# A change to a kernel

A Trainium2 kernel in raw Bass. Each change is traced through the code before it is run; then its result is given, and at the end why.

## The inputs

From the reference program:

~~~python
kernel_name = 'mk_adaln_ffn_d1_seqx_r8_f71a4a'
_drawn_inputs = setup_inputs
def setup_inputs(seed: int=0):
    np.random.seed(seed)
    _w = jnp.asarray
    def _rec_inputs():
        import jax
        import jax.numpy as jnp
        _rk = jax.random.key(seed)
        x = -8.015e-05 + 0.9999 * jax.random.normal(jax.random.fold_in(_rk, 1), (128, 32, 256), jnp.float32)
        _lenS = 32 - jax.random.randint(jax.random.fold_in(_rk, 7), (128,), 0, max(1, 32 // 4) + 1, jnp.int32)
        _lenS2 = 32 - jax.random.randint(jax.random.fold_in(_rk, 8), (128,), 0, max(1, 32 // 4) + 1, jnp.int32)
        cond_1024 = 0.00191187 + 0.999416 * jax.random.normal(jax.random.fold_in(_rk, 11), (128, 128), jnp.float32)
        return (x, cond_1024)
    x, cond_1024 = _rec_inputs()
    def _L0_cond_setup():
        import jax, jax.numpy as jnp
        import numpy as np
        B, N, V_DIM, Q_DIM = (32, 100, 256, 128)
        key = jax.random.key(seed)
        k1, k2, k3, k4 = jax.random.split(key, 4)
        v = jax.random.normal(k1, (B, N, V_DIM), dtype=jnp.float32)
        q = jax.random.normal(k2, (B, Q_DIM), dtype=jnp.float32)
        W3 = jax.random.normal(k3, (Q_DIM, V_DIM), dtype=jnp.float32) * (1.0 / np.sqrt(Q_DIM))
        b3 = jnp.zeros((V_DIM,), dtype=jnp.float32)
        W2 = jax.random.normal(k4, (V_DIM, V_DIM), dtype=jnp.float32) * (1.0 / np.sqrt(V_DIM))
        b2 = jnp.zeros((V_DIM,), dtype=jnp.float32)
        return {'v': v, 'q': q, 'W3': W3, 'b3': b3, 'W2': W2, 'b2': b2}
    _L0_cond_all = _L0_cond_setup()
    _L0_cond_in = {k: v for k, v in _L0_cond_all.items() if k in ('W3', 'b3', 'W2', 'b2')}
    del _L0_cond_all
    def _L0_ffn_setup():
        import jax, jax.numpy as jnp
        import numpy as np
        D_MODEL = 256
        HIDDEN = int(2 * D_MODEL * 4 / 3)
        def ternary_quant(w):
            s = jnp.mean(jnp.abs(w))
            q = jnp.clip(jnp.round(w / s), -1.0, 1.0) * s
            return w + jax.lax.stop_gradient(q - w)
        key = jax.random.key(seed)
        k0, k1, k2, k3 = jax.random.split(key, 4)
        x = jax.random.normal(k0, (4, 512, D_MODEL), dtype=jnp.float32)
        std_in = 1.0 / np.sqrt(D_MODEL)
        std_h = 1.0 / np.sqrt(HIDDEN)
        w1 = jax.random.uniform(k1, (HIDDEN, D_MODEL), jnp.float32, -std_in, std_in)
        w3 = jax.random.uniform(k2, (HIDDEN, D_MODEL), jnp.float32, -std_in, std_in)
        w2 = jax.random.uniform(k3, (D_MODEL, HIDDEN), jnp.float32, -std_h, std_h)
        return {'x': x, 'w1': w1, 'w3': w3, 'w2': w2}
    _L0_ffn_all = _L0_ffn_setup()
    _L0_ffn_in = {k: v for k, v in _L0_ffn_all.items() if k in ('w1', 'w3', 'w2')}
    del _L0_ffn_all
    return {'x': x, 'cond_1024': cond_1024, 'L0_cond_W3': _L0_cond_in['W3'], 'L0_cond_b3': _L0_cond_in['b3'], 'L0_cond_W2': _L0_cond_in['W2'], 'L0_cond_b2': _L0_cond_in['b2'], 'L0_ffn_w1': _L0_ffn_in['w1'], 'L0_ffn_w3': _L0_ffn_in['w3'], 'L0_ffn_w2': _L0_ffn_in['w2']}
def setup_inputs(seed=0):
    import zlib
    import numpy as np
    out = dict(_drawn_inputs(seed))
    spreads = {'L0_cond_b3': (0.0, 0.1), 'L0_cond_b2': (0.0, 0.8)}
    factors = {}
    for name, (base, spread) in spreads.items():
        noise = np.random.default_rng([zlib.crc32(name.encode()), seed]).standard_normal(out[name].shape)
        drawn = base * np.exp(spread * noise) if base else spread * noise
        out[name] = jnp.asarray(drawn.astype(out[name].dtype))
    for name, factor in factors.items():
        out[name] = (out[name] * factor).astype(out[name].dtype)
    return out
~~~

## The kernel

This version passes the check below.

~~~python
from contextlib import ExitStack
import concourse.bass as bass
from concourse import mybir
F32 = mybir.dt.float32
F32R = mybir.dt.float32r
BF16 = mybir.dt.bfloat16
ALU = mybir.AluOpType
ACT = mybir.ActivationFunctionType
AX = mybir.AxisListType
P = 128
WARM_UP = 5
BANK = 512
def adaln_ternary_ffn_kernel(nc, x, cond, W3, b3, W2, b2, w1, w3, w2, out):
    B, S, D = x.shape
    Q = cond.shape[1]
    H = w1.shape[0]
    DC = D // P
    HC = H // P
    HR = H - HC * P
    HR2 = 64
    RM = HR2 + HR
    W2_HALF = (HC + 1) // 2
    STEPS = HC + 1
    GT = BANK
    NG = B * S // GT
    TT = GT // P
    HALVES = 2
    NH = NG * HALVES
    HT = GT // HALVES
    HB = HT // S
    HTT = TT // HALVES
    AHEAD = 2
    EARLY = AHEAD * HALVES
    NCT = 4
    W_COUNT = float(H * D)
    assert B == P and Q == P and HR <= HR2 and RM <= P and NG == 8 and HT % S == 0 and DC == 2 and STEPS == 6 and EARLY == 4
    x_v = x.rearrange("b s d -> (b s) d").rearrange("(g t p) d -> g p t d", t=TT, p=P)
    out_v = out.rearrange("b s d -> (b s) d").rearrange("(g t p) d -> g p t d", t=TT, p=P)
    with ExitStack() as ctx:
        def sb(name, shape, dt):
            return ctx.enter_context(nc.sbuf_tensor(name, shape, dt))
        def sem(name):
            return ctx.enter_context(nc.semaphore(name))
        cond_sb = sb("cond_sb", [P, Q], F32)
        b_rows = sb("b_rows", [2 * DC, P], F32)
        condT = sb("condT", [P, B], F32)
        b_cols = sb("b_cols", [P, 2 * DC], F32)
        b3_col = [b_cols[:, c:c + 1] for c in range(DC)]
        b2_col = [b_cols[:, DC + c:DC + c + 1] for c in range(DC)]
        W3_sb = sb("W3_sb", [P, D], F32)
        W2_sb = sb("W2_sb", [P, DC, D], F32)
        qT = sb("qT", [P, NH, DC, HB], F32)
        w1_sb = sb("w1_sb", [P, STEPS, D], F32)
        w3_sb = sb("w3_sb", [P, STEPS, D], F32)
        w2_sb = sb("w2_sb", [P, DC, H], F32)
        w1_t = sb("w1_t", [P, STEPS, D], BF16)
        w3_t = sb("w3_t", [P, STEPS, D], BF16)
        w2_t = sb("w2_t", [P, DC, H], BF16)
        abs_sums = sb("abs_sums", [P, 3], F32)
        scales = sb("scales", [P, 3], F32)
        limits = sb("limits", [P, 3], F32)
        inverse = sb("inverse", [P, 3], F32)
        checked = sb("checked", [P, 3], F32)
        out_scale = sb("out_scale", [P, 1], F32)
        T13 = sb("T13", [P, DC, 2 * HC * P + 2 * HR2], F32R)
        T2 = sb("T2", [P, STEPS, D], F32R)
        ident = sb("ident", [P, P], F32)
        ident16 = sb("ident16", [P, P], BF16)
        ones = sb("ones", [P, P], F32)
        mix = sb("mix", [P, P], F32)
        blank = sb("blank", [P, BANK], BF16)
        warm = sb("warm", [P, 1], F32)
        xo = sb("xo", [P, NG, TT, D], F32)
        sizes = xo[:, NG - 3:NG].rearrange("p g t d -> p (g t d)")
        size_of = [sizes[:, 0:STEPS * D], sizes[:, STEPS * D:2 * STEPS * D], sizes[:, 0:DC * H]]
        vsum = sb("vsum", [P, 2, DC * HB], F32)
        y = sb("y", [P, 2, DC, HT], F32)
        x1 = sb("x1", [P, 2, DC, HT], F32)
        ct = sb("ct", [P, NCT, DC, HT], F32)
        c_hi = sb("c_hi", [P, NG, DC, GT], F32R)
        c_lo = sb("c_lo", [P, NG, DC, GT], F32R)
        silu = sb("silu", [P, 2, GT], F32)
        gf = sb("gf", [P, 3, GT], F32)
        g_hi = [sb(f"g_hi{j}", [P, GT], F32R) for j in range(HC)]
        g_lo = [sb(f"g_lo{j}", [P, GT], F32R) for j in range(HC)]
        g_rest = sb("g_rest", [P, GT], F32R)
        bank = ctx.enter_context(nc.psum_tensor("bank", [P, 8, BANK], F32))
        h1 = [bank[:, 2 * s, :] for s in range(2)]
        h3 = [bank[:, 2 * s + 1, :] for s in range(2)]
        o = [bank[:, 4 + b, :].rearrange("p (t d) -> p t d", t=2) for b in range(TT // 2)]
        o_last = bank[:, 6, 0:D]
        condT_ps = bank[:, 4, 0:B]
        b_cols_ps = bank[:, 3, 0:2 * DC]
        qT_ps = bank[:, 5, 0:DC * B].rearrange("p (c b) -> p c b", c=DC)
        sums_ps = [bank[:, b, 0:1] for b in (4, 5, 4)]
        w13_ps = [bank[:, 2 * k:2 * k + 2, :].bitcast(BF16) for k in (1, 2)]
        w2_ps = [bank[:, 4 + b, :].bitcast(BF16) for b in range(2)]
        def xT_of(n):
            return bank[:, 0 if n < EARLY and n % 2 else 6, :]
        def z_of(n):
            return bank[:, 1 if n < EARLY and n % 2 else 7, :].rearrange("p (c n) -> p c n", c=DC)
        got_cond, got_W3, got_W2, got_b = sem("got_cond"), sem("got_W3"), sem("got_W2"), sem("got_b")
        got_w1, got_w3, got_w2 = sem("got_w1"), sem("got_w3"), sem("got_w2")
        got_half = [sem(f"got_half{n}") for n in range(EARLY)]
        got_group = [sem(f"got_group{g}") for g in range(AHEAD, NG)]
        stored = sem("stored")
        const_ready = sem("const_ready")
        zeroed = sem("zeroed")
        blank_ready, mix_ready = sem("blank_ready"), sem("mix_ready")
        condT_done, condT_copied = sem("condT_done"), sem("condT_copied")
        b_cols_done, b_cols_copied = sem("b_cols_done"), sem("b_cols_copied")
        q_done, q_ready = sem("q_done"), sem("q_ready")
        abs_done, sums_done, limit_done = sem("abs_done"), sem("sums_done"), sem("limit_done")
        scale_step = sem("scale_step")
        ternary_done = sem("ternary_done")
        checked_done = sem("checked_done")
        early_hi_done = sem("early_hi_done")
        wT_done = sem("wT_done")
        T1_copied, T3_copied, T2_copied = sem("T1_copied"), sem("T3_copied"), sem("T2_copied")
        xT_done, vsum_done, y_done, x1_done = sem("xT_done"), sem("vsum_done"), sem("y_done"), sem("x1_done")
        z_done, relu_done, c_hi_done, c_lo_done = sem("z_done"), sem("relu_done"), sem("c_hi_done"), sem("c_lo_done")
        h1_done, h3_done = sem("h1_done"), sem("h3_done")
        silu_done, g_done, g_hi_done, g_lo_done = sem("silu_done"), sem("g_done"), sem("g_hi_done"), sem("g_lo_done")
        o_done = [sem(f"o_done{b}") for b in range(2)]
        o_free = [sem(f"o_free{b}") for b in range(2)]
        block = ctx.enter_context(nc.Block())
        def by_batch(ap):
            return ap.rearrange("p (b s) -> p b s", s=S)
        def flat(ap):
            return ap.rearrange("p c n -> p (c n)")
        def over_sequence(ap):
            return ap.unsqueeze(2).broadcast_to([P, DC * HB, S])
        def half_of(tensor, n):
            return tensor[:, n // HALVES, :, n % HALVES * HT:(n % HALVES + 1) * HT]
        def rows_of(j):
            return slice(0, P) if j < HC else slice(0, HR)
        def half_at(m, at):
            g, j = m // STEPS, m % STEPS
            return (g + AHEAD) * HALVES + at.index(j) if g + AHEAD < NG and j in at else None
        @block.sync
        def _(sp):
            for free in o_free:
                sp.sem_inc(free, 1)
            def load_half(n):
                g, h = n // HALVES, n % HALVES
                sp.dma_start(xo[:, g, h * HTT:(h + 1) * HTT], x_v[g, :, h * HTT:(h + 1) * HTT]).then_inc(got_half[n], 16)
            sp.dma_start(b_rows[0:DC, :], b3.rearrange("(c p) -> c p", p=P)).then_inc(got_b, 16)
            sp.dma_start(b_rows[DC:2 * DC, :], b2.rearrange("(c p) -> c p", p=P)).then_inc(got_b, 16)
            load_half(0)
            sp.dma_start(W2_sb[:], W2.rearrange("(c p) n -> p c n", p=P)).then_inc(got_W2, 16)
            load_half(1)
            load_half(2)
            sp.wait_ge(zeroed, 2)
            sp.dma_start(w1_sb[:, 0:HC, :], w1[0:HC * P, :].rearrange("(j p) d -> p j d", p=P)).then_inc(got_w1, 16)
            sp.dma_start(w1_sb[0:HR, HC, :], w1[HC * P:H, :]).then_inc(got_w1, 16)
            sp.dma_start(w3_sb[:, 0:HC, :], w3[0:HC * P, :].rearrange("(j p) d -> p j d", p=P)).then_inc(got_w3, 16)
            sp.dma_start(w3_sb[0:HR, HC, :], w3[HC * P:H, :]).then_inc(got_w3, 16)
            load_half(3)
            sp.dma_start(w2_sb[:], w2.rearrange("(c p) h -> p c h", p=P)).then_inc(got_w2, 16)
            for g in range(AHEAD, NG):
                if g == NG - 3:
                    sp.wait_ge(ternary_done, 3)
                sp.dma_start(xo[:, g], x_v[g]).then_inc(got_group[g - AHEAD], 16)
            for g in range(NG - 1):
                for b in range(TT // 2):
                    sp.wait_ge(o_free[b], g + 2)
                    sp.dma_start(out_v[g, :, 2 * b:2 * b + 2], xo[:, g, 2 * b:2 * b + 2]).then_inc(stored, 16)
            for b, t0, t1, n in ((0, 0, 2, 1), (1, 2, 3, 1), (1, 3, 4, 2)):
                sp.wait_ge(o_free[b], NG + n)
                sp.dma_start(out_v[NG - 1, :, t0:t1], xo[:, NG - 1, t0:t1]).then_inc(stored, 16)
            sp.wait_ge(stored, 16 * (NG * (TT // 2) + 1))
        @block.gpsimd
        def _(pool):
            nc.gpsimd.memset(ident[:], 0.0).then_inc(const_ready, 1)
            pool.wait_ge(const_ready, 1)
            nc.gpsimd.affine_select(out=ident[:], in_=ident[:], compare_op=ALU.not_equal, fill=1.0, base=0,
                                    pattern=[[-1, P]], channel_multiplier=1).then_inc(const_ready, 1)
            nc.gpsimd.memset(w1_sb[:, HC, :], 0.0).then_inc(zeroed, 1)
            nc.gpsimd.memset(w3_sb[:, HC, :], 0.0).then_inc(zeroed, 1)
            pool.wait_ge(const_ready, 2)
            nc.gpsimd.tensor_copy(ident16[:], ident[:]).then_inc(const_ready, 1)
            nc.gpsimd.memset(ones[:], 1.0).then_inc(const_ready, 1)
            nc.gpsimd.memset(T2[:, HC, :].bitcast(F32), 0.0).then_inc(zeroed, 1)
            nc.gpsimd.memset(g_rest[:].bitcast(F32), 0.0).then_inc(zeroed, 1)
            def scale_by_q(n):
                pool.wait_ge(y_done, n - EARLY + 1)
                pool.wait_ge(z_done, n - 1)
                nc.gpsimd.tensor_tensor(by_batch(flat(x1[:, n % 2])), by_batch(flat(y[:, n % 2])),
                                        over_sequence(flat(qT[:, n])), ALU.mult).then_inc(x1_done, 1)
            def lo_of_c(n):
                if n < EARLY:
                    pool.wait_ge(early_hi_done, n + 1)
                else:
                    pool.wait_ge(c_hi_done, n - EARLY + 1)
                nc.gpsimd.tensor_tensor(half_of(c_lo, n), ct[:, n % NCT], half_of(c_hi, n).bitcast(F32),
                                        ALU.subtract).then_inc(c_lo_done, 1)
            for n in range(EARLY):
                lo_of_c(n)
            pool.wait_ge(q_ready, DC)
            for n in range(EARLY, NH):
                scale_by_q(n)
                lo_of_c(n)
        @block.scalar
        def _(act):
            act.dma_start(cond_sb[:], cond).then_inc(got_cond, 16)
            act.dma_start(W3_sb[:], W3).then_inc(got_W3, 16)
            act.wait_ge(const_ready, 2)
            nc.scalar.activation(warm[:], ident[:, 0:1], ACT.Silu)
            act.wait_ge(condT_done, 1)
            nc.scalar.copy(condT[:], condT_ps).then_inc(condT_copied, 1)
            act.wait_ge(b_cols_copied, 1)
            act.wait_ge(q_done, DC)
            for c in range(DC):
                nc.scalar.activation(qT[:, :, c, :], qT_ps[:, c, :].rearrange("p (h b) -> p h b", b=HB), ACT.Relu,
                                     bias=b3_col[c]).then_inc(q_ready, 1)
            def relu(n):
                act.wait_ge(z_done, n + 1)
                if n >= NCT:
                    act.wait_ge(c_lo_done, n - NCT + 1)
                for c in range(DC):
                    nc.scalar.activation(ct[:, n % NCT, c, :], z_of(n)[:, c, :], ACT.Relu, bias=b2_col[c]
                                         ).then_inc(relu_done, 1)
            def hi_of_c(n):
                act.wait_ge(relu_done, DC * (n + 1))
                nc.scalar.copy(half_of(c_hi, n), ct[:, n % NCT]).then_inc(c_hi_done, 1)
            def abs_sum(k, w_sb, got, count):
                act.wait_ge(got, count)
                nc.scalar.activation(size_of[k], w_sb[:].rearrange("p a b -> p (a b)"),
                                     ACT.Abs, accum_out=abs_sums[:, k:k + 1]).then_inc(abs_done, 1)
            def signs_of_T13(k, copied):
                act.wait_ge(wT_done, k + 1)
                nc.scalar.activation(T13[:, :, k * HC * P:(k + 1) * HC * P], w13_ps[k][:, :, 0:HC * P], ACT.Sign
                                     ).then_inc(copied, 1)
                rest = 2 * HC * P + k * HR2
                nc.scalar.activation(T13[:, :, rest:rest + HR2], w13_ps[k][:, :, HC * P:HC * P + HR2], ACT.Sign
                                     ).then_inc(copied, 1)
            def signs_of_T2():
                act.wait_ge(wT_done, 3)
                act.wait_ge(zeroed, 4)
                nc.scalar.activation(T2[:, 0:W2_HALF, :],
                                     w2_ps[0][:, 0:W2_HALF * D].rearrange("p (j d) -> p j d", d=D), ACT.Sign
                                     ).then_inc(T2_copied, 1)
                nc.scalar.activation(T2[:, W2_HALF:HC, :],
                                     w2_ps[1][:, 0:(HC - W2_HALF) * D].rearrange("p (j d) -> p j d", d=D), ACT.Sign
                                     ).then_inc(T2_copied, 1)
                for row in (0, HR2):
                    nc.scalar.activation(T2[row:row + HR, HC, :],
                                         w2_ps[1][0:HR, (HC - W2_HALF) * D:(STEPS - W2_HALF) * D], ACT.Sign
                                         ).then_inc(T2_copied, 1)
            relu(0)
            abs_sum(0, w1_sb, got_w1, 32)
            relu(1)
            abs_sum(1, w3_sb, got_w3, 32)
            relu(2)
            signs_of_T13(0, T1_copied)
            relu(3)
            signs_of_T13(1, T3_copied)
            def silu_step(m):
                j = m % STEPS
                r = rows_of(j)
                act.wait_ge(h1_done, m + 1)
                if m >= 2:
                    act.wait_ge(g_done, m - 1)
                nc.scalar.activation(silu[r, m % 2, :], h1[j % 2][r], ACT.Silu, scale=checked[r, 0:1]
                                     ).then_inc(silu_done, 1)
            def hi_step(m):
                j = m % STEPS
                act.wait_ge(g_done, m + 1)
                hi = g_hi[j][:] if j < HC else g_rest[0:HR, :]
                nc.scalar.copy(hi, gf[rows_of(j), m % 3, :]).then_inc(g_hi_done, 1)
            act.wait_ge(checked_done, 1)
            silu_step(0)
            for m in range(NG * STEPS):
                if m == 0:
                    act.wait_ge(ternary_done, 1)
                    abs_sum(2, w2_sb, got_w2, 16)
                if m + 1 < NG * STEPS:
                    silu_step(m + 1)
                n = half_at(m, (2, 5))
                if n is not None:
                    relu(n)
                hi_step(m)
                if n is not None:
                    hi_of_c(n)
                if m == 0:
                    signs_of_T2()
        @block.tensor
        def _(pe):
            def bank_of_x_free(n):
                if n >= EARLY:
                    pe.wait_ge(y_done, n - EARLY) if n > EARLY else pe.wait_ge(x1_done, EARLY)
                elif n >= 2:
                    pe.wait_ge(x1_done, n - 1)
            def transpose_x(n):
                pe.wait_ge(got_half[n] if n < EARLY else got_group[n // HALVES - AHEAD], 16)
                bank_of_x_free(n)
                xT = xT_of(n)
                for c in range(DC):
                    for t in range(HTT):
                        col = c * HT + t * P
                        last = pe.transpose(xT[:, col:col + P],
                                            xo[:, n // HALVES, n % HALVES * HTT + t, c * P:(c + 1) * P], ident[:])
                last.then_inc(xT_done, 1)
            def mix_x(n):
                pe.wait_ge(got_half[n], 16)
                bank_of_x_free(n)
                xT = xT_of(n)
                for c in range(DC):
                    for t in range(HTT):
                        col = c * HT + t * P
                        last = pe.matmul(xT[:, col:col + P],
                                         xo[:, n // HALVES, n % HALVES * HTT + t, c * P:(c + 1) * P], mix[:],
                                         start=True, stop=True)
                last.then_inc(xT_done, 1)
            def project_c(n):
                pe.wait_ge(x1_done, n + 1)
                if n >= EARLY:
                    pe.wait_ge(relu_done, DC * n)
                elif n >= 2:
                    pe.wait_ge(relu_done, DC * (n - 1))
                z = z_of(n)
                for c in range(DC):
                    for k in range(DC):
                        last = pe.matmul(z[:, c, :], W2_sb[:, k, c * P:(c + 1) * P], x1[:, n % 2, k, :],
                                         start=(k == 0), stop=(k == DC - 1))
                last.then_inc(z_done, 1)
            def sum_partitions(k):
                pe.wait_ge(abs_done, k + 1)
                pe.matmul(sums_ps[k], ones[:], abs_sums[:, k:k + 1], start=True, stop=True).then_inc(sums_done, 1)
            def transpose_w13(k, w_t):
                pe.wait_ge(ternary_done, k + 1)
                for c in range(DC):
                    for j in range(STEPS):
                        last = pe.transpose(w13_ps[k][:, c, j * P:(j + 1) * P], w_t[:, j, c * P:(c + 1) * P], ident16[:])
                last.then_inc(wT_done, 1)
            def transpose_w2():
                pe.wait_ge(ternary_done, 3)
                pe.wait_ge(T3_copied, 2)
                for j in range(STEPS):
                    rows = P if j < HC else HR
                    for c in range(DC):
                        col = (j % W2_HALF) * D + c * P
                        last = pe.transpose(w2_ps[j // W2_HALF][0:rows, col:col + P], w2_t[:, c, j * P:j * P + rows],
                                            ident16[:])
                last.then_inc(wT_done, 1)
            pe.wait_ge(blank_ready, 1)
            for _ in range(WARM_UP):
                pe.matmul(bank[:, 7, :], blank[:, 0:P], blank[:], start=True, stop=True)
            pe.wait_ge(const_ready, 2)
            pe.wait_ge(got_cond, 16)
            pe.transpose(condT_ps, cond_sb[:], ident[:]).then_inc(condT_done, 1)
            pe.wait_ge(got_b, 16 * 2)
            pe.transpose(b_cols_ps, b_rows[:], ident[0:2 * DC, 0:2 * DC]).then_inc(b_cols_done, 1)
            pe.matmul(bank[:, 7, :], blank[:, 0:P], blank[:], start=True, stop=True)
            pe.wait_ge(got_W3, 16)
            pe.wait_ge(condT_copied, 1)
            for c in range(DC):
                pe.matmul(qT_ps[:, c, :], W3_sb[:, c * P:(c + 1) * P], condT[:], start=True, stop=True
                          ).then_inc(q_done, 1)
            pe.wait_ge(mix_ready, 6)
            mix_x(0)
            mix_x(1)
            pe.wait_ge(got_W2, 16)
            project_c(0)
            mix_x(2)
            project_c(1)
            pe.wait_ge(q_ready, DC)
            pe.wait_ge(const_ready, 4)
            sum_partitions(0)
            project_c(2)
            mix_x(3)
            sum_partitions(1)
            transpose_w13(0, w1_t)
            project_c(3)
            transpose_w13(1, w3_t)
            def hidden_product(m, dst, col, done):
                g, j = m // STEPS, m % STEPS
                w = P if j < HC else RM
                passes = [(k, part) for k in range(DC) for part in (c_hi, c_lo)]
                for i, (k, part) in enumerate(passes):
                    last = pe.matmul(dst[j % 2][0:w, :], T13[:, k, col:col + w], part[:, g, k, :],
                                     start=(i == 0), stop=(i == len(passes) - 1))
                last.then_inc(done, 1)
            def h1_step(m):
                j = m % STEPS
                if j == 0:
                    pe.wait_ge(c_lo_done, HALVES * (m // STEPS + 1))
                if m >= 2:
                    pe.wait_ge(g_done, m - 1)
                hidden_product(m, h1, (j if j < HC else 2 * HC) * P, h1_done)
            def h3_step(m):
                hidden_product(m, h3, (HC + m % STEPS) * P, h3_done)
            def output_share(m, b, tiles):
                g, j = m // STEPS, m % STEPS
                pe.wait_ge(g_lo_done, m + 1)
                parts = [(g_hi[j], P), (g_lo[j], P)] if j < HC else [(g_rest, RM)]
                if m == 0:
                    pe.wait_ge(T2_copied, 4)
                if j == 0:
                    pe.wait_ge(o_free[b], g + 1)
                for i, (part, rows) in enumerate(parts):
                    for n, (t, out_ps) in enumerate(tiles.items()):
                        last = pe.matmul(out_ps, part[0:rows, t * P:(t + 1) * P], T2[0:rows, j, :],
                                         start=(j == 0 and i == 0 and n == 0), stop=(j == HC),
                                         skip_group_check=True)
                if j == HC:
                    last.then_inc(o_done[b], 1)
            def output_step(m):
                for b in range(TT // 2):
                    output_share(m, b, {2 * b + t: o[b][:, t, :] for t in range(2)})
            pe.wait_ge(x1_done, EARLY)
            pe.wait_ge(relu_done, DC * EARLY)
            pe.wait_ge(T1_copied, 2)
            h1_step(0)
            h1_step(1)
            pe.wait_ge(T3_copied, 2)
            h3_step(0)
            sum_partitions(2)
            h3_step(1)
            LAST = (NG - 1) * STEPS
            for m in range(NG * STEPS):
                j = m % STEPS
                if m >= 2:
                    h1_step(m)
                    if j < HC:
                        h3_step(m)
                if m == 2:
                    transpose_w2()
                n = half_at(m, (0, 2))
                if n is not None:
                    transpose_x(n)
                n = half_at(m, (2, 5))
                if n is not None:
                    project_c(n)
                ready = m - 2
                if 0 <= ready < LAST and ready % STEPS != 0:
                    if ready % STEPS == 1:
                        output_step(ready - 1)
                    output_step(ready)
            last_tiles = [(0, {0: o[0][:, 0, :], 1: o[0][:, 1, :]}), (1, {2: o[1][:, 0, :]}), (1, {3: o_last})]
            for j in range(STEPS - 3):
                for b, tiles in last_tiles:
                    output_share(LAST + j, b, tiles)
            for b, tiles in last_tiles:
                for j in range(STEPS - 3, STEPS):
                    output_share(LAST + j, b, tiles)
        @block.vector
        def _(dve):
            def scale_mixed(n):
                dve.wait_ge(xT_done, n + 1)
                nc.vector.tensor_tensor(by_batch(flat(x1[:, n % 2])), by_batch(xT_of(n)),
                                        over_sequence(flat(qT[:, n])), ALU.mult).then_inc(x1_done, 1)
            def sum_sequence(n):
                dve.wait_ge(xT_done, n + 1)
                nc.vector.tensor_reduce(vsum[:, n % 2, :], by_batch(xT_of(n)), AX.X, ALU.add).then_inc(vsum_done, 1)
            def add_sum(n):
                dve.wait_ge(vsum_done, n - EARLY + 1)
                if n >= 2 + EARLY:
                    dve.wait_ge(x1_done, n - 1)
                nc.vector.scalar_tensor_tensor(
                    out=by_batch(flat(y[:, n % 2])), in0=by_batch(xT_of(n)), scalar=float(S),
                    in1=over_sequence(vsum[:, n % 2, :]), op0=ALU.mult, op1=ALU.add).then_inc(y_done, 1)
            def early_hi(n):
                dve.wait_ge(relu_done, DC * (n + 1))
                nc.vector.tensor_copy(half_of(c_hi, n), ct[:, n % NCT]).then_inc(early_hi_done, 1)
            def flat_weight(w):
                return w[:].rearrange("p a b -> p (a b)")
            def limit(k):
                dve.wait_ge(sums_done, k + 1)
                nc.vector.tensor_scalar(limits[:, k:k + 1], sums_ps[k], 0.5 / W_COUNT, None, ALU.mult
                                        ).then_inc(limit_done, 1)
            def above_limit(k, w_sb, w_t):
                dve.wait_ge(limit_done, k + 1)
                nc.vector.scalar_tensor_tensor(out=flat_weight(w_t), in0=size_of[k], scalar=limits[:, k:k + 1],
                                               in1=flat_weight(w_sb), op0=ALU.is_gt, op1=ALU.mult
                                               ).then_inc(ternary_done, 1)
            def check_scales(cols, step):
                nc.vector.tensor_scalar(scales[:, cols], limits[:, cols], 2.0, None, ALU.mult).then_inc(scale_step, 1)
                dve.wait_ge(scale_step, step + 1)
                nc.vector.reciprocal(inverse[:, cols], scales[:, cols]).then_inc(scale_step, 1)
                dve.wait_ge(scale_step, step + 2)
                nc.vector.scalar_tensor_tensor(out=checked[:, cols], in0=inverse[:, cols], scalar=0.0,
                                               in1=scales[:, cols], op0=ALU.mult, op1=ALU.add
                                               ).then_inc(checked_done, 1)
            nc.vector.memset(blank[:], 0.0).then_inc(blank_ready, 1)
            nc.vector.memset(mix[:], 0.0).then_inc(mix_ready, 1)
            dve.wait_ge(mix_ready, 1)
            for i in range(P // S):
                nc.vector.memset(mix[i * S:(i + 1) * S, i * S:(i + 1) * S], 1.0).then_inc(mix_ready, 1)
            dve.wait_ge(const_ready, 2)
            dve.wait_ge(mix_ready, 5)
            nc.vector.scalar_tensor_tensor(out=mix[:], in0=ident[:], scalar=float(S), in1=mix[:], op0=ALU.mult,
                                           op1=ALU.add).then_inc(mix_ready, 1)
            dve.wait_ge(b_cols_done, 1)
            nc.vector.tensor_copy(b_cols[:], b_cols_ps).then_inc(b_cols_copied, 1)
            dve.wait_ge(q_ready, DC)
            scale_mixed(0)
            scale_mixed(1)
            early_hi(0)
            scale_mixed(2)
            early_hi(1)
            limit(0)
            above_limit(0, w1_sb, w1_t)
            early_hi(2)
            scale_mixed(3)
            limit(1)
            above_limit(1, w3_sb, w3_t)
            check_scales(slice(0, 1), 0)
            early_hi(3)
            def late_weights():
                limit(2)
                above_limit(2, w2_sb, w2_t)
                check_scales(slice(1, 3), 2)
                dve.wait_ge(checked_done, 2)
                nc.vector.tensor_tensor(out_scale[:], checked[:, 1:2], checked[:, 2:3], ALU.mult).then_inc(scale_step, 1)
                dve.wait_ge(scale_step, 5)
            def g_step(m):
                g, j = m // STEPS, m % STEPS
                r = rows_of(j)
                dve.wait_ge(silu_done, m + 1)
                if m >= 3:
                    dve.wait_ge(g_lo_done, m - 2)
                if j < HC:
                    dve.wait_ge(h3_done, g * HC + j + 1)
                second = h3[j % 2] if j < HC else h1[j % 2][HR2:RM, :]
                nc.vector.tensor_tensor(gf[r, m % 3, :], silu[r, m % 2, :], second, ALU.mult).then_inc(g_done, 1)
            def lo_step(m):
                j = m % STEPS
                dve.wait_ge(g_hi_done, m + 1)
                hi = g_hi[j][:] if j < HC else g_rest[0:HR, :]
                lo = g_lo[j][:] if j < HC else g_rest[HR2:RM, :]
                nc.vector.tensor_tensor(lo, gf[rows_of(j), m % 3, :], hi.bitcast(F32), ALU.subtract
                                        ).then_inc(g_lo_done, 1)
            def residual(g, b, out_ps, t0, t1, done):
                dve.wait_ge(o_done[b], done)
                xg = xo[:, g, t0:t1, :]
                nc.vector.scalar_tensor_tensor(out=xg, in0=out_ps, scalar=out_scale[:, 0:1], in1=xg,
                                               op0=ALU.mult, op1=ALU.add).then_inc(o_free[b], 1)
            for m in range(NG * STEPS + 1):
                g, j = m // STEPS, m % STEPS
                if 0 < g < NG and j == 2:
                    for b in range(TT // 2):
                        residual(g - 1, b, o[b], 2 * b, 2 * b + 2, g)
                if m < NG * STEPS:
                    g_step(m)
                n = half_at(m, (0, 2)) if m < NG * STEPS else None
                if n is not None:
                    sum_sequence(n)
                if m == 0:
                    late_weights()
                if m:
                    lo_step(m - 1)
                if n is not None:
                    add_sum(n)
            residual(NG - 1, 0, o[0], 0, 2, NG)
            residual(NG - 1, 1, o[1][:, 0:1, :], 2, 3, NG)
            residual(NG - 1, 1, o_last.unsqueeze(1), 3, 4, NG + 1)
_INS = ["x", "cond_1024", "L0_cond_W3", "L0_cond_b3", "L0_cond_W2", "L0_cond_b2", "L0_ffn_w1", "L0_ffn_w3", "L0_ffn_w2"]
_OUTS = [((128, 32, 256), "float32")]
def kernel(**inputs):
    import numpy as _np
    import concourse.bacc as _bacc
    from concourse import mybir as _mybir
    from concourse.bass_utils import run_bass_kernel_spmd as _run
    nc = _bacc.Bacc("TRN2", target_bir_lowering=False, num_devices=1)
    arrays, args = {}, []
    for name in _INS:
        a = _np.ascontiguousarray(inputs[name])
        arrays[f"in_{name}_dram"] = a
        args.append(nc.dram_tensor(f"in_{name}_dram", a.shape, _mybir.dt.from_np(a.dtype), kind="ExternalInput").ap())
    for i, (shape, dtype) in enumerate(_OUTS):
        dt = _mybir.dt.from_np(_np.dtype(dtype))
        args.append(nc.dram_tensor(f"out_{i}_dram", shape, dt, kind="ExternalOutput").ap())
    adaln_ternary_ffn_kernel(nc, *args)
    r = _run(nc, [arrays], core_ids=[0])
    return r.results[0]["out_0_dram"]
~~~

## The check

Each version is built for the chip and then run in the instruction-level simulator with its race detector on. The run must end, and the outputs must be finite and agree with the reference within bounds. A version can fail by a data race, a semaphore race, a deadlock, NaN or inf, wrong values, a read of memory that it has not written, or a refusal by the build. The simulator fills memory that was never written with NaN and refuses most reads of bytes that still belong to an earlier tile.

## Change 1, to the kernel above

~~~diff
--- before.py
+++ after.py
@@ -21,6 +21,7 @@
     RM = HR2 + HR
     W2_HALF = (HC + 1) // 2
     STEPS = HC + 1
+    PART = STEPS // 2
     GT = BANK
     NG = B * S // GT
     TT = GT // P
@@ -92,8 +93,9 @@
         condT_ps = bank[:, 4, 0:B]
         b_cols_ps = bank[:, 3, 0:2 * DC]
         qT_ps = bank[:, 5, 0:DC * B].rearrange("p (c b) -> p c b", c=DC)
-        sums_ps = [bank[:, b, 0:1] for b in (4, 5, 4)]
-        w13_ps = [bank[:, 2 * k:2 * k + 2, :].bitcast(BF16) for k in (1, 2)]
+        sums_ps = [bank[:, b, 0:1] for b in (4, 5, 6)]
+        w13_ps = [[bank[:, 2 * k + part, :].bitcast(BF16)[:, 0:DC * PART * P].rearrange("p (c n) -> p c n", c=DC)
+                   for part in range(2)] for k in (1, 2)]
         w2_ps = [bank[:, 4 + b, :].bitcast(BF16) for b in range(2)]
         def xT_of(n):
             return bank[:, 0 if n < EARLY and n % 2 else 6, :]
@@ -114,8 +116,9 @@
         scale_step = sem("scale_step")
         ternary_done = sem("ternary_done")
         checked_done = sem("checked_done")
-        early_hi_done = sem("early_hi_done")
+        early_hi_done, early_lo_done = sem("early_hi_done"), sem("early_lo_done")
         wT_done = sem("wT_done")
+        part_done = sem("part_done")
         T1_copied, T3_copied, T2_copied = sem("T1_copied"), sem("T3_copied"), sem("T2_copied")
         xT_done, vsum_done, y_done, x1_done = sem("xT_done"), sem("vsum_done"), sem("y_done"), sem("x1_done")
         z_done, relu_done, c_hi_done, c_lo_done = sem("z_done"), sem("relu_done"), sem("c_hi_done"), sem("c_lo_done")
@@ -159,7 +162,7 @@
             sp.dma_start(w2_sb[:], w2.rearrange("(c p) h -> p c h", p=P)).then_inc(got_w2, 16)
             for g in range(AHEAD, NG):
                 if g == NG - 3:
-                    sp.wait_ge(ternary_done, 3)
+                    sp.wait_ge(ternary_done, 5)
                 sp.dma_start(xo[:, g], x_v[g]).then_inc(got_group[g - AHEAD], 16)
             for g in range(NG - 1):
                 for b in range(TT // 2):
@@ -188,16 +191,17 @@
                 nc.gpsimd.tensor_tensor(by_batch(flat(x1[:, n % 2])), by_batch(flat(y[:, n % 2])),
                                         over_sequence(flat(qT[:, n])), ALU.mult).then_inc(x1_done, 1)
             def lo_of_c(n):
-                if n < EARLY:
-                    pool.wait_ge(early_hi_done, n + 1)
-                else:
-                    pool.wait_ge(c_hi_done, n - EARLY + 1)
+                pool.wait_ge(c_hi_done, n - EARLY + 1)
                 nc.gpsimd.tensor_tensor(half_of(c_lo, n), ct[:, n % NCT], half_of(c_hi, n).bitcast(F32),
                                         ALU.subtract).then_inc(c_lo_done, 1)
-            for n in range(EARLY):
-                lo_of_c(n)
             pool.wait_ge(q_ready, DC)
-            for n in range(EARLY, NH):
+            scale_by_q(EARLY)
+            for n in range(HALVES, EARLY):
+                pool.wait_ge(early_hi_done, n + 1)
+                nc.gpsimd.tensor_tensor(half_of(c_lo, n), ct[:, n % NCT], half_of(c_hi, n).bitcast(F32),
+                                        ALU.subtract).then_inc(early_lo_done, 1)
+            lo_of_c(EARLY)
+            for n in range(EARLY + 1, NH):
                 scale_by_q(n)
                 lo_of_c(n)
         @block.scalar
@@ -215,8 +219,10 @@
                                      bias=b3_col[c]).then_inc(q_ready, 1)
             def relu(n):
                 act.wait_ge(z_done, n + 1)
-                if n >= NCT:
-                    act.wait_ge(c_lo_done, n - NCT + 1)
+                if n >= NCT + EARLY:
+                    act.wait_ge(c_lo_done, n - NCT - EARLY + 1)
+                elif n >= NCT:
+                    act.wait_ge(early_lo_done, n - NCT + 1)
                 for c in range(DC):
                     nc.scalar.activation(ct[:, n % NCT, c, :], z_of(n)[:, c, :], ACT.Relu, bias=b2_col[c]
                                          ).then_inc(relu_done, 1)
@@ -227,15 +233,17 @@
                 act.wait_ge(got, count)
                 nc.scalar.activation(size_of[k], w_sb[:].rearrange("p a b -> p (a b)"),
                                      ACT.Abs, accum_out=abs_sums[:, k:k + 1]).then_inc(abs_done, 1)
-            def signs_of_T13(k, copied):
-                act.wait_ge(wT_done, k + 1)
-                nc.scalar.activation(T13[:, :, k * HC * P:(k + 1) * HC * P], w13_ps[k][:, :, 0:HC * P], ACT.Sign
-                                     ).then_inc(copied, 1)
-                rest = 2 * HC * P + k * HR2
-                nc.scalar.activation(T13[:, :, rest:rest + HR2], w13_ps[k][:, :, HC * P:HC * P + HR2], ACT.Sign
-                                     ).then_inc(copied, 1)
+            def signs_of_T13(k, part, copied):
+                act.wait_ge(part_done, 2 * k + part + 1)
+                first, whole = part * PART, HC - PART if part else PART
+                nc.scalar.activation(T13[:, :, (k * HC + first) * P:(k * HC + first + whole) * P],
+                                     w13_ps[k][part][:, :, 0:whole * P], ACT.Sign).then_inc(copied, 1)
+                if part:
+                    rest = 2 * HC * P + k * HR2
+                    nc.scalar.activation(T13[:, :, rest:rest + HR2], w13_ps[k][part][:, :, whole * P:whole * P + HR2],
+                                         ACT.Sign).then_inc(copied, 1)
             def signs_of_T2():
-                act.wait_ge(wT_done, 3)
+                act.wait_ge(wT_done, 1)
                 act.wait_ge(zeroed, 4)
                 nc.scalar.activation(T2[:, 0:W2_HALF, :],
                                      w2_ps[0][:, 0:W2_HALF * D].rearrange("p (j d) -> p j d", d=D), ACT.Sign
@@ -249,12 +257,14 @@
                                          ).then_inc(T2_copied, 1)
             relu(0)
             abs_sum(0, w1_sb, got_w1, 32)
+            abs_sum(1, w3_sb, got_w3, 32)
             relu(1)
-            abs_sum(1, w3_sb, got_w3, 32)
+            signs_of_T13(0, 0, T1_copied)
             relu(2)
-            signs_of_T13(0, T1_copied)
+            act.wait_ge(ternary_done, 2)
+            abs_sum(2, w2_sb, got_w2, 16)
+            signs_of_T13(1, 0, T3_copied)
             relu(3)
-            signs_of_T13(1, T3_copied)
             def silu_step(m):
                 j = m % STEPS
                 r = rows_of(j)
@@ -270,10 +280,9 @@
                 nc.scalar.copy(hi, gf[rows_of(j), m % 3, :]).then_inc(g_hi_done, 1)
             act.wait_ge(checked_done, 1)
             silu_step(0)
+            signs_of_T13(0, 1, T1_copied)
+            signs_of_T13(1, 1, T3_copied)
             for m in range(NG * STEPS):
-                if m == 0:
-                    act.wait_ge(ternary_done, 1)
-                    abs_sum(2, w2_sb, got_w2, 16)
                 if m + 1 < NG * STEPS:
                     silu_step(m + 1)
                 n = half_at(m, (2, 5))
@@ -327,15 +336,16 @@
             def sum_partitions(k):
                 pe.wait_ge(abs_done, k + 1)
                 pe.matmul(sums_ps[k], ones[:], abs_sums[:, k:k + 1], start=True, stop=True).then_inc(sums_done, 1)
-            def transpose_w13(k, w_t):
-                pe.wait_ge(ternary_done, k + 1)
+            def transpose_w13(k, part, w_t):
+                pe.wait_ge(ternary_done, 2 * k + part + 1)
                 for c in range(DC):
-                    for j in range(STEPS):
-                        last = pe.transpose(w13_ps[k][:, c, j * P:(j + 1) * P], w_t[:, j, c * P:(c + 1) * P], ident16[:])
-                last.then_inc(wT_done, 1)
+                    for j in range(PART):
+                        last = pe.transpose(w13_ps[k][part][:, c, j * P:(j + 1) * P],
+                                            w_t[:, part * PART + j, c * P:(c + 1) * P], ident16[:])
+                last.then_inc(part_done, 1)
             def transpose_w2():
-                pe.wait_ge(ternary_done, 3)
-                pe.wait_ge(T3_copied, 2)
+                pe.wait_ge(ternary_done, 5)
+                pe.wait_ge(T3_copied, 3)
                 for j in range(STEPS):
                     rows = P if j < HC else HR
                     for c in range(DC):
@@ -368,11 +378,14 @@
             pe.wait_ge(const_ready, 4)
             sum_partitions(0)
             project_c(2)
+            sum_partitions(1)
+            transpose_w13(0, 0, w1_t)
             mix_x(3)
-            sum_partitions(1)
-            transpose_w13(0, w1_t)
+            transpose_w13(0, 1, w1_t)
+            transpose_w13(1, 0, w3_t)
             project_c(3)
-            transpose_w13(1, w3_t)
+            pe.wait_ge(x1_done, EARLY - 1)
+            sum_partitions(2)
             def hidden_product(m, dst, col, done):
                 g, j = m // STEPS, m % STEPS
                 w = P if j < HC else RM
@@ -383,8 +396,11 @@
                 last.then_inc(done, 1)
             def h1_step(m):
                 j = m % STEPS
-                if j == 0:
-                    pe.wait_ge(c_lo_done, HALVES * (m // STEPS + 1))
+                g = m // STEPS
+                if j == 0 and g < AHEAD:
+                    pe.wait_ge(early_lo_done, HALVES * (g + 1))
+                elif j == 0:
+                    pe.wait_ge(c_lo_done, HALVES * (g - AHEAD + 1))
                 if m >= 2:
                     pe.wait_ge(g_done, m - 1)
                 hidden_product(m, h1, (j if j < HC else 2 * HC) * P, h1_done)
@@ -409,14 +425,16 @@
                 for b in range(TT // 2):
                     output_share(m, b, {2 * b + t: o[b][:, t, :] for t in range(2)})
             pe.wait_ge(x1_done, EARLY)
+            pe.wait_ge(T1_copied, 1)
+            h1_step(0)
+            transpose_w13(1, 1, w3_t)
             pe.wait_ge(relu_done, DC * EARLY)
-            pe.wait_ge(T1_copied, 2)
-            h1_step(0)
+            pe.wait_ge(T3_copied, 1)
+            h3_step(0)
+            pe.wait_ge(T1_copied, 3)
             h1_step(1)
-            pe.wait_ge(T3_copied, 2)
-            h3_step(0)
-            sum_partitions(2)
             h3_step(1)
+            pe.wait_ge(limit_done, 3)
             LAST = (NG - 1) * STEPS
             for m in range(NG * STEPS):
                 j = m % STEPS
@@ -463,17 +481,21 @@
             def early_hi(n):
                 dve.wait_ge(relu_done, DC * (n + 1))
                 nc.vector.tensor_copy(half_of(c_hi, n), ct[:, n % NCT]).then_inc(early_hi_done, 1)
+            def early_lo(n):
+                dve.wait_ge(early_hi_done, n + 1)
+                nc.vector.tensor_tensor(half_of(c_lo, n), ct[:, n % NCT], half_of(c_hi, n).bitcast(F32), ALU.subtract
+                                        ).then_inc(early_lo_done, 1)
             def flat_weight(w):
                 return w[:].rearrange("p a b -> p (a b)")
             def limit(k):
                 dve.wait_ge(sums_done, k + 1)
                 nc.vector.tensor_scalar(limits[:, k:k + 1], sums_ps[k], 0.5 / W_COUNT, None, ALU.mult
                                         ).then_inc(limit_done, 1)
-            def above_limit(k, w_sb, w_t):
+            def above_limit(k, w_sb, w_t, cols):
                 dve.wait_ge(limit_done, k + 1)
-                nc.vector.scalar_tensor_tensor(out=flat_weight(w_t), in0=size_of[k], scalar=limits[:, k:k + 1],
-                                               in1=flat_weight(w_sb), op0=ALU.is_gt, op1=ALU.mult
-                                               ).then_inc(ternary_done, 1)
+                nc.vector.scalar_tensor_tensor(out=flat_weight(w_t)[:, cols], in0=size_of[k][:, cols],
+                                               scalar=limits[:, k:k + 1], in1=flat_weight(w_sb)[:, cols],
+                                               op0=ALU.is_gt, op1=ALU.mult).then_inc(ternary_done, 1)
             def check_scales(cols, step):
                 nc.vector.tensor_scalar(scales[:, cols], limits[:, cols], 2.0, None, ALU.mult).then_inc(scale_step, 1)
                 dve.wait_ge(scale_step, step + 1)
@@ -494,26 +516,24 @@
             dve.wait_ge(b_cols_done, 1)
             nc.vector.tensor_copy(b_cols[:], b_cols_ps).then_inc(b_cols_copied, 1)
             dve.wait_ge(q_ready, DC)
+            parts = [slice(0, PART * D), slice(PART * D, STEPS * D)]
             scale_mixed(0)
             scale_mixed(1)
             early_hi(0)
             scale_mixed(2)
+            limit(0)
+            above_limit(0, w1_sb, w1_t, parts[0])
+            above_limit(0, w1_sb, w1_t, parts[1])
+            limit(1)
+            above_limit(1, w3_sb, w3_t, parts[0])
+            scale_mixed(3)
             early_hi(1)
-            limit(0)
-            above_limit(0, w1_sb, w1_t)
-            early_hi(2)
-            scale_mixed(3)
-            limit(1)
-            above_limit(1, w3_sb, w3_t)
+            early_lo(0)
+            early_lo(1)
+            above_limit(1, w3_sb, w3_t, parts[1])
             check_scales(slice(0, 1), 0)
-            early_hi(3)
-            def late_weights():
-                limit(2)
-                above_limit(2, w2_sb, w2_t)
-                check_scales(slice(1, 3), 2)
-                dve.wait_ge(checked_done, 2)
-                nc.vector.tensor_tensor(out_scale[:], checked[:, 1:2], checked[:, 2:3], ALU.mult).then_inc(scale_step, 1)
-                dve.wait_ge(scale_step, 5)
+            limit(2)
+            above_limit(2, w2_sb, w2_t, slice(0, DC * H))
             def g_step(m):
                 g, j = m // STEPS, m % STEPS
                 r = rows_of(j)
@@ -546,10 +566,16 @@
                 n = half_at(m, (0, 2)) if m < NG * STEPS else None
                 if n is not None:
                     sum_sequence(n)
-                if m == 0:
-                    late_weights()
                 if m:
                     lo_step(m - 1)
+                if m == 2:
+                    check_scales(slice(1, 3), 2)
+                    dve.wait_ge(checked_done, 2)
+                    nc.vector.tensor_tensor(out_scale[:], checked[:, 1:2], checked[:, 2:3], ALU.mult
+                                            ).then_inc(scale_step, 1)
+                    dve.wait_ge(scale_step, 5)
+                if m in (1, 2):
+                    early_hi(HALVES + m - 1)
                 if n is not None:
                     add_sum(n)
             residual(NG - 1, 0, o[0], 0, 2, NG)
~~~

### Trace

1. Hunks in order.
- `PART = 3`. `sums_ps` uses banks 4, 5, 6. `w13_ps[k][part]` takes one bank each: 2, 3 for w1 and 4, 5 for w3.
- Semaphores `early_lo_done` and `part_done` are new. SP waits `ternary_done` 5 before loading group 5.
- Pool drops halves 0 and 1 of c_lo. It does `scale_by_q(4)`, halves 2 and 3, then the rest.
- `relu` waits are rebased. `signs_of_T13` is split by part. The scalar order changes, and `abs_sum(2)` moves earlier.
- PE: the transposes are split and `sum_partitions(2)` is moved. `h1_step` waits and the order before the loop are changed.
- DVE: `early_lo` is new, `above_limit` is by columns, and the order is new. The later `check_scales` moves to the trip m = 2, and `early_hi(2)`, `early_hi(3)` go into the loop.

2. Shapes. H = 682, so HC = 5, HR = 42, STEPS = 6. A part holds 2*3*128 = 768 bf16 = 1536 bytes, inside a 2 KiB bank. Transposes have 128 columns at offsets that are multiples of 256 bytes, so their pairs are aligned words as the Trainium skill's PSUM page requires. Part 1 has `whole` = 2. It fills T13 columns 384:640 (w1) or 1024:1280 (w3), and the rest reads 256:320 of a 384-wide view. Part 0 covers 0:384 and 640:1024. Every column is written once. The `parts` slices are 0:768 and 768:1536, which are j 0..2 and 3..5 and match the transposes.

3. Does `abs_sum(2)` destroy sizes still in use? It writes `sizes[:, 0:1364]`, over w1's sizes. `act.wait_ge(ternary_done, 2)` covers both w1 column halves. w3's sizes start at 1536, so `ternary_done` 3 and 4 may still be pending. SP overwrites the region only after 5, the w2 comparison. No overlap in time.

4. Bank 4: `limit(0)` reads `sums_ps[0]`, and `transpose_w13(1, 0)` waits `ternary_done` 3, later on DVE. Bank 5: `limit(1)` precedes ternary 4, awaited by `transpose_w13(1, 1)`. Bank 3: `b_cols_ps` was copied long before ternary 2. Bank 2 had no earlier user.

5. Bank 6: could `sum_partitions(2)` meet a read of `xT_of(2)`? `pe.wait_ge(x1_done, EARLY - 1)` covers the third scaling, and `project_c(3)` already waited for 4. The next writer is `transpose_x(4)`, in trip 0, after `pe.wait_ge(limit_done, 3)`. That wait closes the read by `limit(2)`.

6. The first hidden products. `h1_step(0)` writes bank 0, last read by `scale_mixed(3)`; `x1_done` 4 is awaited. It reads T13 0:128, ready at `T1_copied` 1. `h3_step(0)` writes bank 1, last read by `relu(3)`; `relu_done` 8 is awaited. `h1_step(1)` writes bank 2 and `h3_step(1)` bank 3, both after `T1_copied` 3, thus after `signs_of_T13(0, 0)` and `(0, 1)`.

7. Is w3's second part ready when used? `h3_step(1)` and `h3_step(2)` use j 1 and 2, in part 0, covered by `T3_copied` 1. The first use of j = 3 is at m = 3, after `transpose_w2` in m = 2 waited `T3_copied` 3. The tail block at m = 5 is covered too. The same wait protects banks 4 and 5 from `transpose_w2`.

8. Deadlock before the loop. PE: `sum_partitions(0)` needs abs 1; `project_c(2)` needs x1 3 and relu 2; `sum_partitions(1)` abs 2; transpose ternary 1; `mix_x(3)` x1 2; transposes ternary 2 and 3; `project_c(3)` x1 4 and relu 4; `sum_partitions(2)` abs 3. Scalar gives relu 0, abs 1, abs 2, relu 1 (z 2), signs (part 1), relu 2 (z 3), abs 3 (ternary 2), signs (part 3), relu 3 (z 4). DVE gives ternary 1, 2, 3 after sums 1 and 2, then x1 4 after `mix_x(3)`, then `early_hi(1)` on relu 4. None points backwards.

9. Then DVE does `early_lo(0)`, `early_lo(1)`, ternary 4, `checked_done` 1, and `limit(2)` on sums 3. PE's `h1_step(0)` needs `early_lo_done` 2. Scalar's `silu_step(0)` needs checked 1 and h1 1, then signs with part 2 and part 4. Part 4 comes right after `h1_step(0)`, given ternary 4. PE then gets T1 3. The order closes.

10. First loop trips. m = 0: PE does `transpose_x(4)`; DVE does `g_step(0)`, `sum_sequence(4)`, `add_sum(4)` for y 1. Pool scales half 4 with z 3. PE m = 2 issues `h1_step(2)` on g 1, `h3_step(2)`, `transpose_w2` on ternary 5 and T3 3, which releases `signs_of_T2` on `wT_done` 1. Then `transpose_x(5)` on y 1 and `project_c(4)` on x1 5 and relu 8. DVE m = 1 issues `early_hi(2)`, and m = 2 `g_step(2)`, `sum_sequence(5)`, `lo_step(1)`, `early_hi(3)`. Pool next waits `early_hi_done` 3 and 4, then `c_hi_done` 1 from scalar m = 2. `relu(4)` needs z 5, which rests on Pool's earlier `scale_by_q(4)`, and of `early_lo_done` only 1, so Pool's wait closes no cycle.

11. `early_lo_done` has two incrementing engines. Could Pool's increment satisfy a wait for 2? Pool's first follows `early_hi_done` 3. That follows DVE's `g_step(1)`, which needs h3 2, and PE reached that only after waiting `early_lo_done` 2. So values 1, 2 are DVE's and 3, 4 are Pool's, on every schedule. `early_hi_done` has one source.

12. Counts. `relu(4..7)` wait for 1..4, exactly the readers of ct slots 0..3; both early reads of a slot precede its lo increment. `relu(8)` waits `c_lo_done` 1, half 4. `h1_step(6)` waits `early_lo_done` 4; `h1_step(12)` waits `c_lo_done` 2; `h1_step(42)` waits 12, and halves 4..15 give 12.

13. x1 reuse. `scale_mixed(3)` waits `xT_done` 4, whose `mix_x(3)` follows `project_c(1)` on PE; the Trainium skill's TensorE page has matmuls completing in program order. `scale_by_q(4)` waits z 3, after `project_c(2)`, and writes slot 0 while `project_c(3)` reads slot 1.

14. Scales. Column 0 uses `scale_step` 1, 2; the trip m = 2 uses 3, 4, then 5. `limits[:, 2]` is ready, since `above_limit(2, ...)` waited `limit_done` 3. The first residual is at m = 8. The same-engine `early_lo` reads are guarded by `early_hi_done` n + 1. Both `early_lo` operands are in SBUF, starting at partition 0, legal for DVE.

15. Weighing. No fault was met. The riskiest accesses are the sum moved into bank 6, closed by `pe.wait_ge(limit_done, 3)`, and the shared `early_lo_done`, closed by the chain through h3. Values are the same arithmetic in a new order. A pass is forecast.

Verdict before the run: it passes the check (chance of passing: 91 in 100).

### Result

The version passed the check.

## Why change 1 passed

A near version failed with a data race:

~~~text
PsumBankConflict: PSUM bank conflict (core 0): Activation READ(bank) and the earlier PE WRITE(bank) both use PSUM bank 1, partitions 0-31, and nothing orders them: the earlier instruction is PE instruction #77 and engine Activation is only synchronized with PE instructions through #72.
Prior Instruction I-654 :  PE Matmult out=[dt.float32@bank_set+512:[[4096, 128], [1, 512]]] in=[dt.float32r@c_lo_set+512:[[8192, 128], [1, 512]], dt.float32r@T13_set+2048:[[2816, 128], [1, 128]]] start_tensor_calc=False stop_tensor_calc=True tile_size=(128, 128) tile_position=(0, 0)  update:S[h3_done]++1
[cut]
~~~

From that version to this one (the hunks that bear on the fault; 6 others are left out):

~~~diff
--- before.py
+++ after.py
@@ -256,7 +262,8 @@
             signs_of_T13(0, 0, T1_copied)
             relu(2)
-            signs_of_T13(1, 0, T3_copied)
             act.wait_ge(ternary_done, 2)
             abs_sum(2, w2_sb, got_w2, 16)
+            signs_of_T13(1, 0, T3_copied)
+            relu(3)
             def silu_step(m):
                 j = m % STEPS
@@ -276,5 +283,4 @@
             signs_of_T13(0, 1, T1_copied)
             signs_of_T13(1, 1, T3_copied)
-            relu(3)
             for m in range(NG * STEPS):
                 if m + 1 < NG * STEPS:
@@ -418,14 +426,14 @@
                     output_share(m, b, {2 * b + t: o[b][:, t, :] for t in range(2)})
             pe.wait_ge(x1_done, EARLY)
-            pe.wait_ge(relu_done, DC * (EARLY - 1))
             pe.wait_ge(T1_copied, 1)
             h1_step(0)
             transpose_w13(1, 1, w3_t)
+            pe.wait_ge(relu_done, DC * EARLY)
             pe.wait_ge(T3_copied, 1)
-            sum_partitions(2)
             h3_step(0)
             pe.wait_ge(T1_copied, 3)
             h1_step(1)
             h3_step(1)
+            pe.wait_ge(limit_done, 3)
             LAST = (NG - 1) * STEPS
             for m in range(NG * STEPS):
~~~

The easiest place to break is PSUM bank 1. `z_of(3)` lies there, `relu(3)` reads it on the scalar engine, and `h3_step(0)` writes `h3[0]` in the same bank. Change 1 moves the PE wait on `relu_done` from before `h1_step(0)` to after it, but keeps the full `pe.wait_ge(relu_done, DC * EARLY)`, value 8, ahead of `h3_step(0)`. Both increments of `relu(3)` must arrive before the bank is written.

The near version waited only for `DC * (EARLY - 1)`, value 6, which `relu(2)` already supplies. It also placed `relu(3)` after `silu_step(0)` and the last T13 sign copies. The printed PE write goes to `bank` offset 512, which is bank 1. Its T13 offset 2048 is 1408 + 640, so k is 1 in `h3_step(0)`, with `c_lo` and the `h3_done` increment. The Activation read is not printed in full; it is likely `relu(3)`.

Waiting for 8 suits the new scalar order, since `relu(3)` now precedes `silu_step(0)` and needs nothing from `h1_step(0)`.

The rule comes from the message: two engines used one bank and nothing ordered them. The Trainium skill's PSUM page says that such accesses to one bank and quadrant, if they overlap in time, raise a collision. No chip run is shown.

The trace in hindsight. The forecast was right. Step 6 decided it: `h3_step(0)` writes bank 1, "last read by `relu(3)`; `relu_done` 8 is awaited". That is the order the near version lacked. Step 15 ranked bank 6 and `early_lo_done` as riskiest instead, though step 6 had closed the pair that broke nearby. Step 8 correctly places `relu(3)` before the hidden products, so the wait for 8 closes no cycle. The recount gives the same values for `part_done`, `T1_copied`, `T3_copied`, `early_lo_done` and `scale_step`. The simulator pass settles the doubts about deadlock, bank 6 and the two sources of `early_lo_done` for the simulator only.

To carry over. When a wait is moved past a product or a reader is moved later on its engine, list each PSUM bank that the next products overwrite and check that what is awaited covers the last reader, directly or through another engine, here 8 and not 6.
